# A change to a kernel

A Trainium2 kernel in raw Bass. Each change is traced through the code before it is run; then its result is given, and at the end why.

## The inputs

The reference program's inputs, by name, type and shape:

~~~text
x: float32 [4, 512, 256]
ctx_1024: float32 [4, 1024, 256]
mask_BxSxS2_bf1: bool [4, 512, 1024]
L0_xattn_w_sim: float32 [768]
L0_xattn_b_sim: float32 [1]
L0_xattn_W_qv: float32 [1024, 256]
L0_xattn_b_qv: float32 [256]
L0_ffn_gate_w: float32 [12, 256]
L0_ffn_expert_bias: float32 [12]
L0_ffn_w1: float32 [8, 512, 256]
L0_ffn_w2: float32 [8, 256, 512]
L1_xattn_Wq: float32 [256, 256]
L1_xattn_Wkv: float32 [256, 512]
L1_xattn_Wo: float32 [256, 256]
L1_ffn_Wg: float32 [256, 8]
L1_ffn_alpha: float32 [8]
L1_ffn_ln_w: float32 [8, 256]
L1_ffn_ln_b: float32 [8, 256]
L1_ffn_fc1_w: float32 [8, 256, 1024]
L1_ffn_fc1_b: float32 [8, 1024]
L1_ffn_fc2_w: float32 [8, 1024, 256]
L1_ffn_fc2_b: float32 [8, 256]
~~~

## The kernel

This version passes the check below. Parts that the changes do not touch are left out, as marked.

~~~python
from contextlib import ExitStack
import numpy as np
import concourse.bass as bass
from concourse import mybir
F32 = mybir.dt.float32
BF16 = mybir.dt.bfloat16
F32R = mybir.dt.float32r
I32 = mybir.dt.int32
U8 = mybir.dt.uint8
ALU = mybir.AluOpType
ACT = mybir.ActivationFunctionType
AX = mybir.AxisListType
# ... lines 13 to 17 left out
TB = S // P
# ... lines 19 to 64 left out
def variance(nc, m, dve, stat, cols=slice(0, T), steps=0):
    mean_e, m2_e, mean_o, m2_o = (m.bn[:, cols, k] for k in (1, 2, 4, 5))
    nc.vector.tensor_tensor(m.mean2[:, cols], mean_e, mean_o, ALU.add).then_inc(stat, 1)
    nc.vector.tensor_tensor(m.diff[:, cols], mean_e, mean_o, ALU.subtract).then_inc(stat, 1)
    nc.vector.tensor_tensor(m.m2[:, cols], m2_e, m2_o, ALU.add).then_inc(stat, 1)
    dve.wait_ge(stat, steps + 3)
    nc.vector.tensor_scalar(m.mean[:, cols], m.mean2[:, cols], 0.5, None, ALU.mult).then_inc(stat, 1)
    nc.vector.scalar_tensor_tensor(m.dd[:, cols], m.diff[:, cols], 0.25, m.diff[:, cols], ALU.mult, ALU.mult).then_inc(stat, 1)
    dve.wait_ge(stat, steps + 5)
    nc.vector.scalar_tensor_tensor(m.var[:, cols], m.m2[:, cols], 1.0 / D, m.dd[:, cols], ALU.mult, ALU.add).then_inc(stat, 1)
def inverse_std(nc, m, dve, stat, sqrt_done, cols=slice(0, T), steps=0, roots=1):
    dve.wait_ge(sqrt_done, roots)
    nc.vector.reciprocal(m.rstd[:, cols], m.std[:, cols]).then_inc(stat, 1)
    dve.wait_ge(stat, steps + 7)
def stats_chain(nc, m, dve, stat, sqrt_done, cols=slice(0, T), steps=0, roots=1):
    variance(nc, m, dve, stat, cols, steps)
    inverse_std(nc, m, dve, stat, sqrt_done, cols, steps, roots)
# ... lines 82 to 89 left out
def attention0(nc, m, dram):
    with ExitStack() as ctx:
# ... lines 92 to 133 left out
        names = ("bn_done head_in x_in0 x_in1 wsim_in const_in w_in raw_in00 raw_in01 raw_in10 raw_in11 stat sqrt_done "
# ... lines 135 to 145 left out
        with nc.Block() as block:
# ... lines 147 to 181 left out
            def _(pe):
# ... lines 183 to 217 left out
                def values(b, pair, part):
                    q = b % 2
                    pe.wait_ge(s["pt_lo"], (b * TB + pair * 2 + 2) * 2)
                    if pair == 0 and part == 0:
# ... lines 222 to 226 left out
                    js = range(part * (JC // 2), (part + 1) * (JC // 2))
                    for k in range(KD):
                        ks = slice(k * P, (k + 1) * P)
                        mm = three_passes([(cn_hi[q][:, j, ks], cn_lo[q][:, j, ks], pt_hi[:, j, ts], pt_lo[:, j, ts])
                                           for j in js], av[:, k * S + ts.start:k * S + ts.stop], part == 0, part == 1)
                    if pair and part:
# ... lines 233 to 326 left out
            def _(act):
                def root(cols, steps):
                    act.wait_ge(s["stat"], steps)
                    nc.scalar.activation(m.std[:, cols], m.var[:, cols], ACT.Sqrt,
                                         bias=m.const[:, C_EPS:C_EPS + 1]).then_inc(s["sqrt_done"], 1)
# ... lines 332 to 409 left out
            def _(dve):
# ... lines 411 to 458 left out
                def add_projection(p):
                    dve.wait_ge(s["bias_added"], p + 1)
                    for half in range(2):
                        dve.wait_ge(s["proj_done"], 2 * p + half + 1)
                        xs = m.x[:, p * TB + 2 * half:p * TB + 2 * half + 2, :]
                        nc.vector.tensor_tensor(xs, xs, ex[:, half * 512:(half + 1) * 512].rearrange("p (t d) -> p t d", d=D),
# ... lines 465 to 471 left out
                stats_chain(nc, m, dve, s["stat"], s["sqrt_done"], FIRST, 0, 1)
# ... lines 473 to 482 left out
                stats_chain(nc, m, dve, s["stat"], s["sqrt_done"], REST, 7, 2)
# ... lines 484 to 549 left out
                        norm_enc(b + 2)
                    add_projection(p)
            @block.gpsimd
            def _(pool):
                def split_low(n, hi, lo):
                    for half in range(2):
                        split_low_half(n, hi, lo, half)
                def split_low_half(n, hi, lo, half):
                    pool.wait_ge(s["raw_hi"], n * 2 + half + 1)
                    nc.gpsimd.tensor_tensor(parts_of(lo, half), raw_of(n, half), parts_of(hi, half),
                                            ALU.subtract).then_inc(s["raw_lo"], 1)
                def normal(b, t):
                    g = b * TB + t
                    pool.wait_ge(s["inv_done"], g + 1)
                    apart(m, pool)
                    nc.gpsimd.tensor_scalar(prob[t % 2][:], prob[t % 2][:], rinv[:, g:g + 1], 1.0,
                                            ALU.mult, ALU.mult).then_inc(s["prob_ready"], 1)
                def add_bias(b):
                    pool.wait_ge(s["enc_ready"], b * TB + TB)
                    xs = m.x[:, b * TB:(b + 1) * TB, :]
                    nc.gpsimd.tensor_tensor(xs, xs, bqv[:].unsqueeze(1).broadcast_to([P, TB, D]), ALU.add).then_inc(s["bias_added"], 1)
                nc.gpsimd.memset(zero[:], 0.0).then_inc(s["zero_ready"], 1)
                pool.wait_ge(s["raw_lo"], KD)
                split_low_half(1, cn_hi[0], cn_lo[0], 0)
                normal(0, 0)
                normal(0, 1)
                normal(0, 2)
                pool.wait_ge(s["raw_lo"], 2 * KD)
                split_low_half(2, ct_hi[1], ct_lo[1], 0)
                normal(0, 3)
                pool.wait_ge(s["w_in"], 64)
                add_bias(0)
                for b in range(1, B + 1):
                    p, now, more, q = b - 1, b < B, b < B - 1, b % 2
                    if now:
                        normal(b, 0)
                        if b == 1:
                            pool.wait_ge(s["raw_lo"], 3 * KD)
                        split_low(2 * b + 1, cn_hi[q], cn_lo[q])
                        normal(b, 1)
                        if more:
                            split_low(2 * b + 2, ct_hi[1 - q], ct_lo[1 - q])
                        normal(b, 2)
                    pool.wait_ge(s["hq_a"], p + 1)
                    pool.wait_ge(s["hq_d"], p + 1)
                    nc.gpsimd.tensor_tensor(prod_t[:], enc_t[p % 3][:], hq_t[:], ALU.mult).then_inc(s["prod_ready"], 1)
                    if now:
                        normal(b, 3)
                        add_bias(b)
def attention1(nc, m, dram):
    with ExitStack() as ctx:
        sem = lambda n: nc.alloc_semaphore(name=n)
        sb = lambda n, s, d=F32: ctx.enter_context(nc.sbuf_tensor("c_" + n, s, d))
        ps = lambda n, s: ctx.enter_context(nc.psum_tensor("c_" + n, s, F32))
        xn = m.rows
        xn_hi, xn_lo = (sb(f"xn_{p}", [P, KD, S], F32R) for p in ("hi", "lo"))
        ctx_t = m.stage
        ctx_hi, ctx_lo = (a[:, 0:4, :].rearrange("p (k h) j -> p k (h j)", k=KD) for a in (m.split_hi, m.split_lo))
        wkv_hi, wkv_lo = (a[:, 4:6, :] for a in (m.split_hi, m.split_lo))
        wq_hi, wq_lo = (a[:, 6, :].rearrange("p (k d) -> p k d", k=KD) for a in (m.split_hi, m.split_lo))
        mask = sb("mask", [P, TB, M], U8)
        minf = sb("minf", [P, TB, M], BF16)
        q_hi, q_lo = (sb(f"q_{p}", [P, KD, S], F32R) for p in ("hi", "lo"))
        k_hi, k_lo = (sb(f"k_{p}", [P, KD, M], F32R) for p in ("hi", "lo"))
        v2 = sb("v2", [P, JC, H, 2 * HD], F32R)
        prob = [sb(f"prob{q}", [P, M]) for q in range(4)]
        pt_hi, pt_lo = ([sb(f"pt_{p}{q}", [P, JC, S], F32R) for q in range(2)] for p in ("hi", "lo"))
        att_part = sb("att_part", [P, S])
        att_t = sb("att_t", [P, KD, S])
        att_odd = sb("att_odd", [P, 2 * P])
        wo = sb("wo", [P, KD, D])
        nmax = sb("nmax", [P, 4])
        rsum = sb("rsum", [P, 4])
        rinv = sb("rinv", [P, 4])
        tiles = lambda a: a.rearrange("p (t d) -> p t d", d=D)
        y_of = [(xn[:], tiles(ctx_t[:])), (tiles(prob[0][:]), tiles(prob[1][:])), (tiles(prob[2][:]), tiles(prob[3][:])),
                (tiles(att_t[:].rearrange("p k s -> p (k s)")), xn[:])]
        cols = lambda b, more=1: slice(b * TB, (b + more) * TB)
        sc = [ps(f"sc{q}", [P, M]) for q in range(2)]
        tp = [ps(f"tp{q}", [P, S]) for q in range(2)]
# ... lines 630 to 636 stand in the diff
        UP = 2 * TB
        PIECES = 2 * KD
        def three(a_hi, a_lo, b_hi, b_lo):
            return (a_hi, b_hi), (a_hi, b_lo), (a_lo, b_hi)
        def unit(b, u, side):
            return (b * UP + u) * 2 + side
        def ctx_piece(p):
            half, k = divmod(p, KD)
            return k, slice(half * 512, (half + 1) * 512)
        def ctx_raw(b, p):
            return ctx_t[:, p % 2 * 512:(p % 2 + 1) * 512]
        def heads_out(b, hp, pair):
            if b % 2 and hp == 0 and pair == 0:
                return att_odd[:]
            return att_t[:, hp, pair * 2 * P:(pair + 1) * 2 * P]
        def value_part(n):
            return n // 4, n // 2 % 2, n % 2
        with nc.Block() as block:
            @block.sync
            def _(sp):
                def load_ctx(b, p):
                    k, hs = ctx_piece(p)
                    sp.dma_start(ctx_raw(b, p), dram["ctx_t"][k * P:(k + 1) * P, b * M + hs.start:b * M + hs.stop]
                                 ).then_inc(s[f"ctx_in{p}"], 16)
                def load_mask(b):
                    sp.dma_start(mask[:], dram["mask"][b * S:(b + 1) * S, :]
                                 .rearrange("(t p) j -> p t j", p=P)).then_inc(s["mask_in"], 16)
                def out_rows(b):
                    sp.wait_ge(s["x_ready"], 2 * b + 2)
                    sp.dma_start(dram["out"][b * S:(b + 1) * S, :].rearrange("(t p) d -> p t d", p=P),
                                 m.x[:, b * TB:(b + 1) * TB, :]).then_inc(m.out_ready, 16)
                def load_y(b, k):
                    sp.dma_start(y_of[b][k], dram["ybuf"][k * ROWS + b * S:k * ROWS + (b + 1) * S, :]
                                 .rearrange("(t p) d -> p t d", p=P)).then_inc(s[f"y{b}_in"], 16)
                for k in range(2):
                    load_y(0, k)
                load_mask(0)
                for b in (1, 2):
                    for k in range(2):
                        load_y(b, k)
                load_y(3, 0)
                sp.dma_start(wo[:], dram["Wo"].rearrange("(k p) d -> p k d", p=P)).then_inc(s["wo_in"], 16)
                sp.wait_ge(s["xn_tp"], KD)
                load_y(3, 1)
                sp.wait_ge(s["x_sum"], 2 * TB)
                for b in range(1, B):
                    for p in range(PIECES):
                        if b > 1 or p >= 2:
                            sp.wait_ge(s["ctx_lo"], PIECES * b + p - 1)
                        load_ctx(b, p)
                        if p == 1:
                            sp.wait_ge(s["mfin_ready"], TB * b)
                            load_mask(b)
                            if b == 1:
                                sp.dma_start(m.b1[:], dram["b1"]).then_inc(m.bias_in, 16)
                                sp.dma_start(m.ln_w[:], dram["ln_w"]).then_inc(m.bias_in, 16)
                                sp.dma_start(m.ln_b[:], dram["ln_b"]).then_inc(m.bias_in, 16)
                    if b > 1:
                        out_rows(b - 2)
                out_rows(B - 2)
                sp.dma_start(dram["out"][T * P:(T + 1) * P, :], m.x[:, 0, :]).then_inc(m.out_ready, 16)
                out_rows(B - 1)
            @block.gpsimd
            def _(pool):
                pool.sem_inc(s["minf_ready"], 1)
                pool.sem_inc(s["ctx_lo"], PIECES)
                def ctx_low(b, p):
                    k, hs = ctx_piece(p)
                    pool.wait_ge(s["ctx_hi"], b * PIECES + p + 1)
                    nc.gpsimd.tensor_tensor(ctx_lo[:, k, hs], ctx_raw(b, p), ctx_hi[:, k, hs], ALU.subtract).then_inc(s["ctx_lo"], 1)
                def mask_tile(b, t):
                    if t == 0:
                        pool.wait_ge(s["mask_in"], b * 16 + 16)
                    pool.wait_ge(s["minf_ready"], b * TB + t + 1)
                    apart(m, pool)
                    nc.gpsimd.tensor_scalar(minf[:, t, :], mask[:, t, :], -1.0, BIG, ALU.add, ALU.mult).then_inc(s["mfin_ready"], 1)
                    pool.wait_ge(s["mfin_ready"], b * TB + t + 1)
                    apart(m, pool)
                    nc.gpsimd.tensor_scalar(minf[:, t, :], minf[:, t, :], 10.0, 1.0, ALU.mult, ALU.mult).then_inc(s["minf_ready"], 1)
                def normal(b, u):
                    for side in range(2):
                        n, w = unit(b, u, side), (2 * u + side) % 4
                        pool.wait_ge(s["inv_done"], n + 1)
                        apart(m, pool)
# ... lines 721 to 735 stand in the diff
                mask_tile(0, 1)
                for k in range(2):
                    add_experts(2, k)
                for b in range(B):
                    for u in range(UP):
                        normal(b, u)
                        if b == 0 and u < 2:
                            add_experts(3, u)
                            mask_tile(0, 2 + u)
                        if b < B - 1:
                            if u in (3, 5):
                                ctx_low(b + 1, u - 3)
                                ctx_low(b + 1, u - 2)
                            if u >= TB:
                                mask_tile(b + 1, u - TB)
            @block.tensor
            def _(pe):
                def three_passes(out, parts):
                    pairs = [p for part in parts for p in three(*part)]
                    for n, (lhs, rhs) in enumerate(pairs):
                        mm = nc.tensor.matmul(out, lhs, rhs, start=(n == 0), stop=(n == len(pairs) - 1))
                    return mm
                def turn_x(k, bank):
                    for t in range(TB):
                        mm = nc.tensor.transpose(bank[:, t * P:(t + 1) * P], xn[:, t, k * P:(k + 1) * P], ident)
                    mm.then_inc(s["xn_tp"], 1)
                def k_proj(c, half, bank):
                    cs = slice(c * P, (c + 1) * P)
                    hs = slice(half * 512, (half + 1) * 512)
                    three_passes(bank, [(wkv_hi[:, k, cs], wkv_lo[:, k, cs], ctx_hi[:, k, hs], ctx_lo[:, k, hs])
                                           for k in range(KD)]).then_inc(s["k_done"], 1)
                def q_proj(c, bank):
                    cs = slice(c * P, (c + 1) * P)
                    three_passes(bank, [(wq_hi[:, k, cs], wq_lo[:, k, cs], xn_hi[:, k, :], xn_lo[:, k, :])
                                           for k in range(KD)]).then_inc(s["q_done"], 1)
                def v_proj(c, bank):
                    for j in range(2):
                        js = slice((c * 2 + j) * P, (c * 2 + j + 1) * P)
                        mm = three_passes(bank[:, j * D:(j + 1) * D],
                                          [(ctx_hi[:, k, js], ctx_lo[:, k, js], wkv_hi[:, k, D:2 * D], wkv_lo[:, k, D:2 * D])
                                           for k in range(KD)])
                    mm.then_inc(s["v_done"], 1)
                def scores(b, u):
                    hp, t = divmod(u, TB)
                    ts = slice(t * P, (t + 1) * P)
                    if t == 0:
                        pe.wait_ge(s["k_lo"], (b * KD + hp) * 2 + 2)
                        pe.wait_ge(s["q_lo"], b * KD + hp + 1)
                    if b or u:
                        pe.wait_ge(s["max_done"], unit(b, u, 0))
                    for half in range(2):
                        hs = slice(half * 512, (half + 1) * 512)
                        for n, (qx, kx) in enumerate(three(q_hi, q_lo, k_hi, k_lo)):
                            for side in range(2):
                                rows = slice(side * HD, (side + 1) * HD)
                                mm = nc.tensor.matmul(sc[side][:, hs], qx[rows, hp, ts], kx[rows, hp, hs],
                                                      start=(n == 0), stop=(n == 2))
                    mm.then_inc(s["qk_done"], 1)
                def turn(b, u, side):
                    n = unit(b, u, side)
                    pe.wait_ge(s["prob_ready"], n + 1)
                    for half, done in enumerate(("tp_lo", "tp_hi")):
                        if n:
                            pe.wait_ge(s["pt_lo"], n * 2 - 1 + half)
                        for j in range(JC // 2):
                            at = half * 512 + j * P
                            mm = nc.tensor.transpose(tp[half][:, j * P:(j + 1) * P], prob[(2 * u + side) % 4][:, at:at + P], ident)
                        mm.then_inc(s[done], 1)
                def values(b, n):
                    hp, pair, side = value_part(n)
                    pe.wait_ge(s["pt_lo"], unit(b, hp * TB + pair * 2 + 1, side) * 2 + 2)
                    if b * 8 + n:
                        pe.wait_ge(s["att_ready"], b * 8 + n)
                    ts = slice(pair * 2 * P, (pair + 1) * 2 * P)
                    for part in range(2):
                        for j in range(JC):
                            mm = nc.tensor.matmul(av[:, side * 2 * P:(side + 1) * 2 * P], v2[:, j, hp * 2 + side, :],
                                                  (pt_hi, pt_lo)[part][side][:, j, ts],
                                                  start=(part == 0 and j == 0), stop=(part == 1 and j == JC - 1))
                    mm.then_inc(s["av_done"], 1)
# ... lines 816 to 826 left out
                pe.wait_ge(s["xn_ready"], TB)
# ... lines 828 to 835 left out
                for b in range(B):
# ... lines 837 to 880 left out
                    if before:
                        pe.wait_ge(s["wo_in"], 16)
# ... lines 883 to 891 left out
                    if more:
                        if before:
                            pe.wait_ge(s["x_ready"], b * 2)
                        pe.wait_ge(s["xn_ready"], b * TB + 2 * TB)
# ... lines 896 to 903 left out
                    if more:
                        pe.wait_ge(s["xn_lo"], b * KD + 2 * KD)
                        pe.wait_ge(s["ctx_lo"], b * PIECES + PIECES + 2)
# ... lines 907 to 909 left out
                    if more:
                        pe.wait_ge(s["k_lo"], b * 4 + 5)
                        pe.wait_ge(s["ctx_lo"], b * PIECES + 2 * PIECES)
# ... lines 913 to 932 left out
            def _(act):
                def x_norm(b, t):
                    act.wait_ge(s["stat"], 15)
                    nc.scalar.activation(xn[:, t, :], m.x[:, ds(b * TB + t, 1), :].rearrange("p a d -> p (a d)"), ACT.Identity,
                                         scale=m.rstd[:, ds(b * TB + t, 1)], bias=m.nmr[:, ds(b * TB + t, 1)]).then_inc(s["xn_ready"], 1)
                def ctx_high(b, p):
# ... lines 939 to 941 left out
                    nc.scalar.activation(ctx_hi[:, k, hs], ctx_raw(b, p), ACT.Copy).then_inc(s["ctx_hi"], 1)
                def x_high(b, k, bank):
                    act.wait_ge(s["xn_tp"], b * KD + k + 1)
# ... lines 945 to 979 left out
                def root(b, more, steps):
                    act.wait_ge(s["stat"], steps)
                    nc.scalar.activation(m.std[:, cols(b, more)], m.var[:, cols(b, more)], ACT.Sqrt,
                                         bias=m.const[:, C_EPS:C_EPS + 1]).then_inc(s["sqrt_done"], 1)
                act.sem_inc(s["ctx_hi"], PIECES)
# ... lines 985 to 999 left out
                        k_high(b, 1, 0, xb[:])
                    high_and_exp(b, 0)
                    if before:
                        head_part(b - 1, 5)
                        k_high(b, 1, 1, xb[:])
                        high_parts(b - 1, 7, 1)
                    q_high(b, 1, xb)
                    high_and_exp(b, 1)
                    if before:
                        head_part(b - 1, 6)
                    high_parts(b, 0, 1)
                    if before:
                        head_part(b - 1, 7)
                    if before:
                        v_high(b, 0, xb[:])
                    high_parts(b, 1, 0)
                    exponentials(b, 2, 0)
                    if before:
                        v_high(b, 1, xb[:])
                    exponentials(b, 2, 1)
                    high_parts(b, 1, 1)
                    if before:
                        v_high(b, 2, xb[:])
                        v_high(b, 3, xb[:])
                    high_and_exp(b, 3)
                    head_part(b, 0)
                    high_parts(b, 2, 1)
                    if b == 0:
                        root(1, B - 1, 13)
                    if more:
                        ctx_high(b + 1, 0)
                        ctx_high(b + 1, 1)
                        if b:
                            x_norm(b + 1, 0)
                    high_and_exp(b, 4)
                    head_part(b, 1)
                    high_parts(b, 3, 1)
                    if more:
                        for t in range(1 if b else 0, TB):
                            x_norm(b + 1, t)
                    if more:
                        x_high(b + 1, 0, xb)
                    high_and_exp(b, 5)
                    head_part(b, 2)
                    if more:
                        x_high(b + 1, 1, xb)
                    high_parts(b, 4, 1)
                    if more:
                        ctx_high(b + 1, 2)
                        ctx_high(b + 1, 3)
                    if more:
                        k_high(b + 1, 0, 0, xb[:])
                    high_and_exp(b, 6)
                    head_part(b, 3)
                    if more:
                        k_high(b + 1, 0, 1, xb[:])
                    high_parts(b, 5, 1)
                    if more:
                        q_high(b + 1, 0, xb)
                    high_and_exp(b, 7)
                    head_part(b, 4)
                    high_parts(b, 6, 1)
                high_parts(B - 1, 7, 0)
                head_part(B - 1, 5)
                high_parts(B - 1, 7, 1)
                for n in (6, 7):
                    head_part(B - 1, n)
                nc.scalar.activation(m.spare1[:], m.const[:, C_EPS:C_EPS + 1], ACT.Sqrt)
            @block.vector
            def _(dve):
                def x_low(b, k, bank):
                    dve.wait_ge(s["xn_hi"], b * KD + k + 1)
                    nc.vector.tensor_tensor(xn_lo[:, k, :], bank[:], xn_hi[:, k, :], ALU.subtract).then_inc(s["xn_lo"], 1)
                def add_experts(n):
                    t, k = n % TB, n // TB
                    if n == 0:
                        dve.wait_ge(s["y0_in"], 32)
                    if k:
                        dve.wait_ge(s["x_sum"], n - TB + 1)
                    nc.vector.scalar_tensor_tensor(m.x[:, t, :], y_of[0][k][:, t, :], m.g[:, k, t:t + 1], m.x[:, t, :],
# ... lines 1080 to 1086 stand in the diff
                def k_low(b, c, half, bank):
                    hs = slice(half * 512, (half + 1) * 512)
                    dve.wait_ge(s["k_hi"], (b * KD + c) * 2 + half + 1)
                    nc.vector.tensor_tensor(k_lo[:, c, hs], bank, k_hi[:, c, hs], ALU.subtract).then_inc(s["k_lo"], 1)
                def q_low(b, c, bank):
                    dve.wait_ge(s["q_hi"], b * KD + c + 1)
                    nc.vector.scalar_tensor_tensor(q_lo[:, c, :], bank[:], SCALE, q_hi[:, c, :],
                                                   ALU.mult, ALU.subtract).then_inc(s["q_lo"], 1)
                def v_low(b, c, bank):
                    dve.wait_ge(s["v_hi"], b * 4 + c + 1)
                    js = slice(2 * c, 2 * c + 2)
                    nc.vector.tensor_tensor(v2[:, js, :, HD:2 * HD], bank.rearrange("p (j h d) -> p j h d", h=H, d=HD),
                                            v2[:, js, :, 0:HD], ALU.subtract).then_inc(s["v_lo"], 1)
                def maximum(b, u, side):
                    t, w = u % TB, (2 * u + side) % 4
                    if side == 0:
                        dve.wait_ge(s["qk_done"], b * UP + u + 1)
                        dve.wait_ge(s["minf_ready"], b * TB + t + 2)
                    apart(m, dve)
                    nc.vector.tensor_tensor_reduce(out=prob[w][:], in0=sc[side][:], in1=minf[:, t, :], scale=-1.0,
                                                   scalar=BIG, op0=ALU.add, op1=ALU.min,
                                                   accum_out=nmax[:, w:w + 1]).then_inc(s["max_done"], 1)
                def invert(b, u, side):
                    w = (2 * u + side) % 4
                    dve.wait_ge(s["exp_done"], unit(b, u, side) + 1)
                    nc.vector.reciprocal(rinv[:, w:w + 1], rsum[:, w:w + 1]).then_inc(s["inv_done"], 1)
                def low_parts(b, u, side):
                    t = u % TB
                    for half in range(2):
                        js = slice(half * 4, half * 4 + 4)
                        dve.wait_ge(s["pt_hi"], unit(b, u, side) * 2 + half + 1)
                        nc.vector.tensor_tensor(pt_lo[side][:, js, t * P:(t + 1) * P], tp[half][:].rearrange("p (j i) -> p j i", i=P),
                                                pt_hi[side][:, js, t * P:(t + 1) * P], ALU.subtract).then_inc(s["pt_lo"], 1)
                def head_sum(b, n):
                    hp, pair, side = value_part(n)
                    mine = slice(0, HD) if side == 0 else slice(HD, P)
                    ts = slice(pair * 2 * P, (pair + 1) * 2 * P)
                    dve.wait_ge(s["att_half"], b * 8 + n + 1)
                    nc.vector.tensor_tensor(heads_out(b, hp, pair)[mine, :], av[mine, side * 2 * P:(side + 1) * 2 * P], att_part[mine, ts],
                                            ALU.add).then_inc(s["att_ready"], 1)
                def add_projection(b, half, bank):
                    dve.wait_ge(s["proj_done"], b * 2 + half + 1)
                    xs = m.x[:, ds(b * TB + 2 * half, 2), :]
                    nc.vector.tensor_tensor(xs, xs, bank[:].rearrange("p (t d) -> p t d", d=D),
                                            ALU.add).then_inc(s["x_ready"], 1)
                def new_stats(b):
                    dve.wait_ge(s["x_ready"], b * 2 + 2)
                    batch_stats(nc, m, b)
                def both_maxima(b, u):
                    maximum(b, u, 0)
                    maximum(b, u, 1)
                def low_and_inverse(b, u):
                    if u:
                        low_parts(b, u - 1, 0)
                    elif b:
                        low_parts(b - 1, 7, 0)
                    invert(b, u, 0)
                    invert(b, u, 1)
                def late_scale(b, more, steps, roots):
                    inverse_std(nc, m, dve, s["stat"], s["sqrt_done"], cols(b, more), steps, roots)
                    nc.vector.scalar_tensor_tensor(m.nmr[:, cols(b, more)], m.mean[:, cols(b, more)], -1.0, m.rstd[:, cols(b, more)],
                                                   ALU.mult, ALU.mult).then_inc(s["stat"], 1)
                for n in range(2 * TB):
                    add_experts(n)
                summed(0)
                dve.wait_ge(s["x_bn"], 1)
                stats_chain(nc, m, dve, s["stat"], s["sqrt_done"], cols(0))
                for t in range(TB):
                    normalise(nc, m, xn[:, t, :], t).then_inc(s["xn_ready"], 1)
                k_low(0, 0, 0, xb[:])
                k_low(0, 0, 1, av[:])
                for k in range(KD):
                    x_low(0, k, tp[k])
                k_low(0, 1, 0, sc[0][:, 0:512])
                k_low(0, 1, 1, sc[0][:, 512:1024])
                v_low(0, 0, sc[1][:, 0:512])
                v_low(0, 1, sc[1][:, 512:1024])
                q_low(0, 0, xb)
                v_low(0, 2, av[:])
# ... lines 1166 to 1172 stand in the diff
                    else:
                        v_low(0, 3, tp[0][:])
                    low_and_inverse(b, 0)
                    if before:
                        k_low(b, 1, 1, xb[:])
                        head_sum(b - 1, 5)
                        low_parts(b - 1, 7, 1)
# ... lines 1180 to 1186 stand in the diff
                    if before:
                        head_sum(b - 1, 6)
                    low_parts(b, 0, 1)
                    if before:
                        head_sum(b - 1, 7)
                    if b == 0:
                        summed(2)
                    both_maxima(b, 2)
                    if before:
                        v_low(b, 0, xb[:])
                    low_parts(b, 1, 0)
                    invert(b, 2, 0)
                    if before:
                        v_low(b, 1, xb[:])
                    invert(b, 2, 1)
                    low_parts(b, 1, 1)
                    if before:
                        v_low(b, 2, xb[:])
                    if b == 0:
                        summed(3)
                        dve.wait_ge(s["x_bn"], B)
                        variance(nc, m, dve, s["stat"], cols(1, B - 1), 7)
                    both_maxima(b, 3)
                    if before:
                        v_low(b, 3, xb[:])
                    low_and_inverse(b, 3)
                    head_sum(b, 0)
                    low_parts(b, 2, 1)
                    both_maxima(b, 4)
                    if b == 0:
                        late_scale(1, B - 1, 7, 2)
                    if before:
                        add_projection(b - 1, 0, xb)
                    low_and_inverse(b, 4)
                    if before:
                        add_projection(b - 1, 1, xb)
                    head_sum(b, 1)
                    low_parts(b, 3, 1)
                    both_maxima(b, 5)
                    if more:
                        x_low(b + 1, 0, xb)
                    low_and_inverse(b, 5)
                    if more:
                        x_low(b + 1, 1, xb)
                    head_sum(b, 2)
                    low_parts(b, 4, 1)
                    both_maxima(b, 6)
                    if more:
                        k_low(b + 1, 0, 0, xb[:])
                    low_and_inverse(b, 6)
                    if more:
                        k_low(b + 1, 0, 1, xb[:])
                    head_sum(b, 3)
                    low_parts(b, 5, 1)
                    both_maxima(b, 7)
                    if more:
                        q_low(b + 1, 0, xb)
                    low_and_inverse(b, 7)
                    head_sum(b, 4)
                    low_parts(b, 6, 1)
                    if before:
                        new_stats(b - 1)
                low_parts(B - 1, 7, 0)
                head_sum(B - 1, 5)
                low_parts(B - 1, 7, 1)
                for n in (6, 7):
                    head_sum(B - 1, n)
                add_projection(B - 1, 0, xb)
                add_projection(B - 1, 1, tp[1])
                new_stats(B - 1)
def experts(nc, m, dram, layer):
    first = layer == 0
    ne = 12 if first else E
    F = 512 if first else 1024
    FC = F // P
    FH = FC // 2
    HC = FH * P
    WL = LANES if first else 2
    PAIRS = T // 2
    TPX = 3
# ... lines 1267 to 1271 left out
    with ExitStack() as ctx:
# ... lines 1273 to 1359 left out
        names = ("w_in b2_in stat sqrt_done xn_act xn_dve xn_tp xn_t logit_done logit_ready "
# ... lines 1361 to 1374 left out
        def flat_part(tile, part):
            return tile[:, ds(part, 1), :].rearrange("p a j -> p (a j)")
# ... lines 1377 to 1385 left out
        with nc.Block() as block:
            @block.sync
            def _(sp):
# ... lines 1389 to 1410 left out
                if not first:
                    sp.wait_ge(s["xn_out"], 32)
                    sp.wait_ge(s["xn_tp"], PAIRS)
# ... lines 1414 to 1480 left out
            def _(act):
# ... lines 1482 to 1490 left out
                act.wait_ge(s["stat"], 6)
                nc.scalar.activation(m.std[:], m.var[:], ACT.Sqrt, bias=m.const[:, C_EPS:C_EPS + 1]).then_inc(s["sqrt_done"], 1)
                act.wait_ge(s["stat"], 8)
# ... lines 1494 to 1496 left out
                for i in range(PAIRS):
                    act.wait_ge(s["xn_tp"], i + 1)
# ... lines 1499 to 1517 left out
                def step(n, j, turn):
# ... lines 1519 to 1537 left out
                    if first:
                        part = split_part(n, j, turn)
                        if part is not None:
                            act.wait_ge(s["raw_in"], 48)
                            nc.scalar.activation(flat_part(m.split_hi, part), flat_part(raw, part), ACT.Copy).then_inc(s["split_hi"], 1)
# ... lines 1543 to 1546 left out
            def _(pe):
# ... lines 1548 to 1550 left out
                def turn_pair(i):
# ... lines 1552 to 1561 left out
                    mm.then_inc(s["xn_tp"], 1)
# ... lines 1563 to 1656 left out
            def _(dve):
# ... lines 1658 to 1662 left out
                stats_chain(nc, m, dve, s["stat"], s["sqrt_done"])
                V.scalar_tensor_tensor(m.nmr[:], m.mean[:], -1.0, m.rstd[:], ALU.mult, ALU.mult).then_inc(s["stat"], 1)
# ... lines 1665 to 1818 left out
                def step(n, j, turn):
# ... lines 1820 to 1824 left out
                    if first:
                        part = split_part(n, j, turn)
                        if part is not None:
                            dve.wait_ge(s["split_hi"], part + 1)
                            V.tensor_tensor(flat_part(m.split_lo, part), flat_part(raw, part), flat_part(m.split_hi, part),
# ... lines 1830 to 1913 left out
~~~

## The check

Each version is built for the chip and then run in the instruction-level simulator with its race detector on. The run must end, and the outputs must be finite and agree with the reference within bounds. A version can fail by a data race, a semaphore race, a deadlock, NaN or inf, wrong values, a read of memory that it has not written, or a refusal by the build. The simulator fills memory that was never written with NaN and refuses most reads of bytes that still belong to an earlier tile.

## Change 1, to the kernel above

~~~diff
--- before.py
+++ after.py
@@ -630,7 +630,7 @@
         xb = ps("xb", [P, S])
         av = ps("av", [P, S])
         ident = m.const[:, C_IDENT:C_IDENT + P]
-        names = ("wo_in y0_in y1_in y2_in y3_in x_sum sum_p x_bn stat sqrt_done ctx_in0 ctx_in1 ctx_in2 ctx_in3 mask_in mfin_ready minf_ready ctx_hi ctx_lo xn_ready xn_tp "
+        names = ("wo_in y0_in y1_in y2_in y3_in x_sum sum_p sum_d1 sum_d2 sum_d3 x_bn stat sqrt_done ctx_in0 ctx_in1 ctx_in2 ctx_in3 mask_in mfin_ready minf_ready ctx_hi ctx_lo xn_ready xn_tp "
                  "xn_hi xn_lo q_done q_hi q_lo k_done k_hi k_lo v_done v_hi v_lo qk_done max_done exp_done inv_done prob_ready "
                  "tp_lo tp_hi pt_hi pt_lo av_done att_half att_ready proj_done x_ready").split()
         s = {n: sem("c_" + n) for n in names}
@@ -721,15 +721,16 @@
                         nc.gpsimd.tensor_scalar(prob[w][:], prob[w][:], rinv[:, w:w + 1], 1.0,
                                                 ALU.mult, ALU.mult).then_inc(s["prob_ready"], 1)
                 def add_experts(b, k):
-                    part = ((b - 1) * 2 + k) * (TB + 1)
+                    part = (b - 1) * 2 + k
                     pool.wait_ge(s[f"y{b}_in"], 32)
                     apart(m, pool)
                     for t in range(TB):
                         nc.gpsimd.tensor_scalar(y_of[b][k][:, t, :], y_of[b][k][:, t, :], m.g[:, k, b * TB + t:b * TB + t + 1],
                                                 1.0, ALU.mult, ALU.mult).then_inc(s["sum_p"], 1)
-                    pool.wait_ge(s["sum_p"], part + TB)
-                    xs = m.x[:, b * TB:(b + 1) * TB, :]
-                    nc.gpsimd.tensor_tensor(xs, xs, y_of[b][k], ALU.add).then_inc(s["sum_p"], 1)
+                    pool.wait_ge(s["sum_p"], (part + 1) * TB)
+                    if k:
+                        pool.wait_ge(s[f"sum_d{b}"], 16)
+                    nc.gpsimd.dma_start(m.x[:, b * TB:(b + 1) * TB, :], y_of[b][k], accum_op=ALU.add).then_inc(s[f"sum_d{b}"], 16)
                 mask_tile(0, 0)
                 for k in range(2):
                     add_experts(1, k)
@@ -1080,7 +1081,7 @@
                                                    ALU.mult, ALU.add).then_inc(s["x_sum"], 1)
                 def summed(b):
                     if b:
-                        dve.wait_ge(s["sum_p"], b * 2 * (TB + 1))
+                        dve.wait_ge(s[f"sum_d{b}"], 32)
                     else:
                         dve.wait_ge(s["x_sum"], 2 * TB)
                     batch_stats(nc, m, b).then_inc(s["x_bn"], 1)
@@ -1166,7 +1167,7 @@
                 for b in range(B):
                     before, more = b > 0, b < B - 1
                     if b == 0:
-                        dve.wait_ge(s["sum_p"], 2 * (TB + 1))
+                        dve.wait_ge(s["sum_d1"], 32)
                     both_maxima(b, 0)
                     if before:
                         k_low(b, 1, 0, xb[:])
@@ -1180,7 +1181,7 @@
                     else:
                         summed(1)
                     if b == 0:
-                        dve.wait_ge(s["sum_p"], 4 * (TB + 1))
+                        dve.wait_ge(s["sum_d2"], 32)
                     both_maxima(b, 1)
                     q_low(b, 1, xb)
                     low_and_inverse(b, 1)
~~~

### Trace

1. The diff, in order.
 - Hunk 1: three semaphores `sum_d1`, `sum_d2`, `sum_d3` join the list in `attention1`.
 - Hunk 2: in Pool's `add_experts(b, k)`, `part` loses its factor `(TB + 1)`, the `sum_p` target changes, a `sum_d{b}` wait is added for k = 1, and the elementwise add into `m.x` becomes an accumulating DMA.
 - Hunk 3: `summed(b)` waits on `sum_d{b}` for 32.
 - Hunks 4 and 5: the waits before `both_maxima(0, 0)` and `both_maxima(0, 1)` move to `sum_d1` and `sum_d2`, at 32.

2. Names. The semaphores are read through `s[f"sum_d{b}"]` with b in 1, 2, 3, the only batches Pool's `add_experts` receives: (1,0), (1,1), (2,0), (2,1), (3,0), (3,1). Batch 0 stays with DVE on `x_sum`. The list grows from 46 names to 49. The skill's overview gives 256 hardware semaphores per core; the other phases' lists are left out, so the total cannot be formed, and three more is a small growth.

3. Counts of `sum_p`, with TB = 4 (1024 columns viewed as tiles of D = 256). The four `tensor_scalar` calls each add 1, and the DMA no longer adds to it. First call: part = 0, wait 4, four increments so far. Second: part = 1, wait 8. (2,0): part = 2, wait 12. (3,1): part = 5, wait 24, equal to 6 × 4. Could an increment from elsewhere meet one of these? Every printed increment of `sum_p` is in this function, on one queue, and each target equals everything issued up to then. All four scalings must therefore be complete.

4. Does the DMA read the scaled tile too early? It is issued by Pool after `pool.wait_ge(s["sum_p"], (part + 1) * TB)`. GpSimd's completion means the data has landed in SBUF, so the sequencer cannot start the transfer before the scaled bytes are there. The raw bytes came from SP under `y{b}_in`, two transfers of 16, and the wait for 32 is kept. For b = 3 that wait covers `load_y(3, 1)`, which SP issues after `xn_tp` reaches KD.

5. Legality. The operands are `m.x[:, b * TB:(b + 1) * TB, :]` and `y_of[b][k]`, both [128, 4, 256], both in SBUF. `y_of[2][1]` is `tiles(prob[3][:])`; `y_of[3][0]` is `att_t` flattened and retiled; `y_of[3][1]` is `xn[:]`. Partitions remain in dim 0 and later dims stay within the row, 1024 elements in all. The Trainium skill's DMA page ties per-element accumulation to the GpSimd issuer, and that is `nc.gpsimd` here. No destination element is named twice. The row is one contiguous run per partition, so descriptors are few.

6. Two accumulates into the same bytes. k = 0 and k = 1 of one batch both read and rewrite `m.x[:, 4b:4b+4]`. The same page warns that accumulating DMAs on the same bytes lose additions unless the earlier one's semaphore has been awaited. With k = 1 the code runs `pool.wait_ge(s[f"sum_d{b}"], 16)` before issuing. At that moment only the k = 0 transfer has ever added to this semaphore, so 16 is its full count and partial increments from another transfer cannot fill it. A separate semaphore per batch matters: the batch 2 transfers may run beside the end of batch 1 without mixing counts. The final 32 means both are complete.

7. Other accesses to those `m.x` bytes during the transfers. DVE's `add_experts(n)` indexes `m.x[:, t, :]` with t = n % 4, tiles 0 to 3; Pool's batches are 4–7, 8–11 and 12–15. DVE's `batch_stats(nc, m, b)` follows `summed`'s wait of 32 for its own b. ACT's `x_norm(b + 1, t)` waits `stat` ≥ 15. The printed stat count is 7 from `stats_chain(cols(0))`, 6 from `variance(..., 7)` giving 13, then the reciprocal at 14 and `nmr` at 15. That variance is issued after `summed(1)`, `summed(2)` and `summed(3)`, so 15 lies behind all six DMAs. `add_projection` and the `out_rows` reads come later on that chain. The earlier contents of `m.x` come from the preceding phase; the boundary is the end of its block, as DVE's own batch 0 read also needs.

8. Reuse of the source tiles. Formerly Pool's add had finished reading when `sum_p` reached its target; now the DMA reads until `sum_d` does.
 - b = 1 reads `prob[0]` and `prob[1]`. `maximum(0, 0, side)` writes w = 0 and 1, after `dve.wait_ge(s["sum_d1"], 32)`.
 - b = 2 reads `prob[2]` and `prob[3]`. `maximum(0, 1, side)` writes w = 2 and 3, after the `sum_d2` wait of 32. ACT's and Pool's later writes to prob follow from these through `max_done`, `exp_done` and `inv_done`.
 - b = 3 reads `att_t` and `xn`. The next printed write of `att_t` is `head_sum(0, 0)`, placed on DVE after `summed(3)`. The next writes to `xn` are the `x_norm` calls at stat 15, also behind `summed(3)`.
 Does Pool itself overwrite a source with a transfer in flight? `add_experts(1, 1)` scales `prob[1]` while the first DMA reads `prob[0]`; `mask_tile` touches `minf`. `normal(0, 0)` writes `prob[0]` only after `inv_done`, long past `sum_d1`. No overlap is found.

9. Can the added waits close a cycle? Pool's first new wait is for its own DMA, which needs only descriptor generation. A DVE port lock can delay that but a DVE semaphore wait holds no port. DVE stops at `sum_d1` ≥ 32; Pool reaches both batch 1 calls after `mask_tile(0, 0)`, needing `mask_in` and `y1_in`, neither dependent on DVE maxima. At `sum_d2`, Pool runs `mask_tile(0, 1)` and batch 2, again independent of `both_maxima(0, 1)`. Batch 3: Pool does `normal(0, 0)`, `add_experts(3, 0)`, `mask_tile(0, 2)`. DVE's `both_maxima(0, 2)` needs `minf_ready` ≥ 4, which is the seeded 1 plus tiles 0, 1, 2. `normal(0, 1)` needs `inv_done` from `low_and_inverse(0, 1)`, ahead of `summed(3)`. Then (3,1) waits for its own first DMA. `load_y(3, 1)` needs only `xn_tp`, from DVE's early normalisation. No cycle.

10. Values. The scale rounds to fp32 in place, then the DMA adds fp32 to fp32, k = 0 before k = 1, the same sums as before. All `sum_d` transfers are awaited by DVE before the phase ends.

11. Weighing. The riskiest new access is the second read-modify-write of one `m.x` batch; `pool.wait_ge(s[f"sum_d{b}"], 16)` closes it, and the waits for 32 close the reuse of `prob`, `att_t` and `xn`. What remains is the semaphore total and builder rules on the accumulating form, which no printed line turns against it. The forecast is that the version passes.

Verdict before the run: it passes the check (chance of passing: 83 in 100).

### Result

The version passed the check.

## Why change 1 passed

A near version failed with a semaphore race:

~~~text
SemaphoreRace: DVE (I-8235) waits for semaphore $111 c_sum_d >= 32, which can be met by Pool (I-5038) (incremented it to 16), Pool (I-5047) (incremented it to 32) and also by Pool (I-5038) (incremented it to 16), Pool (I-5061) (incremented it to 48): on hardware the wait may pass after either.
~~~

From that version to this one:

~~~diff
--- before.py
+++ after.py
@@ -631,5 +631,5 @@
         av = ps("av", [P, S])
         ident = m.const[:, C_IDENT:C_IDENT + P]
-        names = ("wo_in y0_in y1_in y2_in y3_in x_sum sum_p sum_d x_bn stat sqrt_done ctx_in0 ctx_in1 ctx_in2 ctx_in3 mask_in mfin_ready minf_ready ctx_hi ctx_lo xn_ready xn_tp "
+        names = ("wo_in y0_in y1_in y2_in y3_in x_sum sum_p sum_d1 sum_d2 sum_d3 x_bn stat sqrt_done ctx_in0 ctx_in1 ctx_in2 ctx_in3 mask_in mfin_ready minf_ready ctx_hi ctx_lo xn_ready xn_tp "
                  "xn_hi xn_lo q_done q_hi q_lo k_done k_hi k_lo v_done v_hi v_lo qk_done max_done exp_done inv_done prob_ready "
                  "tp_lo tp_hi pt_hi pt_lo av_done att_half att_ready proj_done x_ready").split()
@@ -730,6 +730,6 @@
                     pool.wait_ge(s["sum_p"], (part + 1) * TB)
                     if k:
-                        pool.wait_ge(s["sum_d"], part * 16)
-                    nc.gpsimd.dma_start(m.x[:, b * TB:(b + 1) * TB, :], y_of[b][k], accum_op=ALU.add).then_inc(s["sum_d"], 16)
+                        pool.wait_ge(s[f"sum_d{b}"], 16)
+                    nc.gpsimd.dma_start(m.x[:, b * TB:(b + 1) * TB, :], y_of[b][k], accum_op=ALU.add).then_inc(s[f"sum_d{b}"], 16)
                 mask_tile(0, 0)
                 for k in range(2):
@@ -1082,5 +1082,5 @@
                 def summed(b):
                     if b:
-                        dve.wait_ge(s["sum_d"], b * 32)
+                        dve.wait_ge(s[f"sum_d{b}"], 32)
                     else:
                         dve.wait_ge(s["x_sum"], 2 * TB)
@@ -1168,5 +1168,5 @@
                     before, more = b > 0, b < B - 1
                     if b == 0:
-                        dve.wait_ge(s["sum_d"], 32)
+                        dve.wait_ge(s["sum_d1"], 32)
                     both_maxima(b, 0)
                     if before:
@@ -1182,5 +1182,5 @@
                         summed(1)
                     if b == 0:
-                        dve.wait_ge(s["sum_d"], 64)
+                        dve.wait_ge(s["sum_d2"], 32)
                     both_maxima(b, 1)
                     q_low(b, 1, xb)
~~~

The weakest place is DVE's completion wait. `add_experts(2, 0)` has k = 0, so it waits for no earlier accumulate. Its DMA can therefore be in flight beside the one from `add_experts(1, 1)`. If both added to one semaphore, DVE could not tell which transfers had raised the count.

The near version did that: `.then_inc(s["sum_d"], 16)` for all batches, with DVE waiting `s["sum_d"], 32`. The message says that wait can be met by I-5038 and I-5047, or by I-5038 and I-5061. By issue order these are likely (1,0), (1,1) and (2,0). DVE could then pass with `add_experts(1, 1)` unfinished, and read `m.x` or overwrite `prob[1]` too early. The rule comes from the message, and the Trainium skill's DMA page agrees: two DMAs in flight on one semaphore can fill each other's count.

Here `.then_inc(s[f"sum_d{b}"], 16)` gives each batch its own semaphore, to which only two DMAs add. `pool.wait_ge(s[f"sum_d{b}"], 16)` orders the second behind the first's full count, as that page requires for accumulates on the same bytes. DVE's 32 is then the total of exactly those two. Behaviour on a chip is not run.

The trace in hindsight. Step 6 decided it: the second accumulate waits for the first's full 16, and separate semaphores let batches overlap "without mixing counts". Mixed counts are the near version's fault. The recount agrees: 46 to 49 names, `sum_p` targets 4, 8, 12 and 24, stat at 7, 13 and 15, `minf_ready` 4.

Step 2's semaphore total, step 7's block boundary before batch data in `m.x`, and step 10's rounding rested on left-out lines or assumption. The pass settles, for the simulator and build only, that the accumulating DMA is accepted, the semaphores fit and the values agree.

To carry over. When a compute add becomes an accumulating DMA, check, for every wait on its semaphore, that each increment the wait does not count is ordered after the wait or after the increments that it counts. A DMA of a later batch that the wait does not count and that is ordered after neither needs another semaphore.
